# A change to a kernel

A Trainium2 kernel in Tile for eight cores. Each change is traced through the code before it is run; then its result is given, and at the end why.

## The inputs

From the reference program:

~~~python
kernel_name = 'mk_seq_preln_d1_jaxref_r4_a699bd'
~~~

The reference program's inputs, by name, type and shape, before any split over the cores:

~~~text
L0_attn_x: bfloat16 [8, 1024, 256]
L0_attn_w_qkva: bfloat16 [768, 256]
L0_attn_gamma: bfloat16 [256]
L0_ffn_router_w: bfloat16 [256, 8]
L0_ffn_w0_kernel: bfloat16 [8, 256, 1368]
L0_ffn_w1_kernel: bfloat16 [8, 256, 1368]
L0_ffn_wo_kernel: bfloat16 [8, 1368, 256]
~~~

## The kernel

This version passes the check below. Lines that stand in the diff are not repeated here, as marked.

~~~python
# ... lines 1 to 3 stand in the diff
from concourse.libnrt import (
    PhysicalAddress,
    get_dma_mask_from_physical,
    logical_to_physical_core_id,
)
F32 = mybir.dt.float32
F16 = mybir.dt.float16
BF16 = mybir.dt.bfloat16
I32 = mybir.dt.int32
U32 = mybir.dt.uint32
U16 = mybir.dt.uint16
ALU = mybir.AluOpType
ACTF = mybir.ActivationFunctionType
ET = mybir.EngineType
X = mybir.AxisListType.X
T = 1024
D = 256
H = 1368
E = 8
C = 256
KT = T // 128
HC = 11
LN_EPS = 1e-5
def input_shard_spec():
    return {"L0_attn_x": (("core_a", "core_b", "hbm"), None, None)}
def chunk_rows(c):
    return 128 if c < 10 else H - 1280
def kernel(tc, ins, outs):
    nc = tc.nc
    x_d = ins["L0_attn_x"]
    wq_d = ins["L0_attn_w_qkva"]
    gm_d = ins["L0_attn_gamma"]
    rw_d = ins["L0_ffn_router_w"]
    w0_d = ins["L0_ffn_w0_kernel"]
    w1_d = ins["L0_ffn_w1_kernel"]
    wo_d = ins["L0_ffn_wo_kernel"]
    out = outs[0]
    with (
# ... lines 42 to 47 stand in the diff
        for q in range(4):
            eng = nc.sync if q % 2 == 0 else nc.scalar
# ... lines 50 to 57 stand in the diff
        for e in range(E):
            w0 = wp.tile([128, 2, H], BF16, name="w0")
            w1 = wp.tile([128, 2, H], BF16, name="w1")
            wo = wp.tile([128, HC, D], BF16, name="wo")
            if e == 0:
                nc.vector.tensor_copy(w0[0:1, 0, 0:1], xs[0:1, 7, 0:1])
                nc.vector.tensor_copy(w0[0:1, 0, 0:1], xs[0:1, 5, 0:1])
            nc.sync.dma_start(out=w0[:], in_=w0_d[e].rearrange("(p j) h -> p j h", j=2))
            nc.sync.dma_start(out=w1[:], in_=w1_d[e].rearrange("(p j) h -> p j h", j=2))
            nc.sync.dma_start(out=wo[:, 0:10, :], in_=wo_d[e, 0:1280, :].rearrange("(c p) m -> p c m", p=128))
            nc.sync.dma_start(out=wo[0 : H - 1280, 10, :], in_=wo_d[e, 1280:H, :])
            w0s.append(w0)
            w1s.append(w1)
            wos.append(wo)
        warm = cp.tile([128, 512], BF16, name="warm")
        nc.vector.memset(warm[:], 0.0)
        one = cp.tile([128, 1], F32, name="one")
        nc.vector.memset(one[:], 1.0)
        dummy = cp.tile([128, 4], F32, name="dummy")
        nc.scalar.activation(dummy[:, 0:1], one[:], ACTF.Sigmoid)
        idb = cp.tile([128, 128], BF16, name="idb")
        nc.gpsimd.memset(idb[:], 0.0)
        nc.gpsimd.affine_select(
            out=idb[:], in_=idb[:], compare_op=ALU.not_equal, fill=1.0, base=0,
            pattern=[[-1, 128]], channel_multiplier=1,
        )
        idf = cp.tile([128, 128], F32, name="idf")
        nc.vector.tensor_copy(idf[:], idb[:])
        mhalf = cp.tile([128, KT], F32, name="mhalf")
        nc.vector.memset(mhalf[:], -0.5)
        ones256 = cp.tile([128, 128], BF16, name="ones256")
        nc.vector.memset(ones256[:], 1.0 / D)
        onesb = cp.tile([128, 128], BF16, name="onesb")
# ... lines 91 to 98 stand in the diff
        mv2 = cp.tile([128, KT, 2], F32, name="mv2")
        rstd = cp.tile([128, KT], F32, name="rstd")
        lg = cp.tile([128, KT, E], F32, name="lg")
        oh = cp.tile([128, 2, KT, E], BF16, name="oh")
        mx = cp.tile([128, KT, 8], F32, name="mx")
# ... lines 104 to 110 stand in the diff
            tc.psum_pool(name="pa", bufs=1) as pp,
        ):
            pw_ = pp.tile([128, 512], F32, name="pwarm", tag="att", bufs=4)
            for i in range(8):
                nc.tensor.matmul(pw_[:], lhsT=warm[:, 0:128], rhs=warm[:], start=True, stop=True)
            h = ap_.tile([128, KT, D], F32, name="h")
            for f in range(2):
                ks = slice(f * 4, f * 4 + 4)
                for k in range(f * 4, f * 4 + 4):
                    st = cp.tile([128, 6], F32, name=f"st{k}")
                    nc.vector.bn_stats(out=st[:], in_=xs[:, k, :])
                    nc.vector.bn_aggr(out=mv[:, k, :], in_=st[:])
                vfl = cp.tile([128, 4], F32, name=f"vfl{f}")
                nc.vector.tensor_scalar(vfl[:], mv[:, ks, 1], LN_EPS, 1e-24 / D, ALU.add, ALU.mult)
                nc.vector.tensor_tensor(vfl[:], vfl[:], mv[:, ks, 1], ALU.max)
                r1 = cp.tile([128, 4], F32, name=f"r1{f}")
                nc.gpsimd.tensor_tensor(r1[:], vfl[:], mhalf[:, 0:4], ALU.pow)
                nmr = cp.tile([128, 4], F32, name=f"nmr{f}")
                nc.vector.scalar_tensor_tensor(nmr[:], mv[:, ks, 0], -1.0, r1[:], ALU.mult, ALU.mult)
                for kk in range(4):
                    k = f * 4 + kk
                    if kk < 2:
                        nc.vector.tensor_scalar(
                            h[:, k, :], xs[:, k, :], mv[:, k, 0:1], r1[:, kk : kk + 1], ALU.subtract, ALU.mult
                        )
                    else:
                        nc.scalar.activation(
                            h[:, k, :], xs[:, k, :], ACTF.Identity, bias=nmr[:, kk : kk + 1], scale=r1[:, kk : kk + 1]
                        )
            trif = cp.tile([128, 128], F32, name="trif")
            nc.gpsimd.memset(trif[:], 1.0)
            nc.gpsimd.affine_select(
                out=trif[:], in_=trif[:], compare_op=ALU.is_gt, fill=0.0, base=0,
                pattern=[[1, 128]], channel_multiplier=-1,
            )
            trib = cp.tile([128, 128], BF16, name="trib")
# ... lines 147 to 154 stand in the diff
            nc.gpsimd.iota(io128[:], pattern=[[128, 24]], base=0, channel_multiplier=0, allow_small_or_imprecise_dtypes=True)
            nio = cp.tile([128, 128], F16, name="nio")
            nc.gpsimd.iota(nio[:], pattern=[[-1, 128]], base=0, channel_multiplier=0, allow_small_or_imprecise_dtypes=True)
            nc.gpsimd.tensor_scalar(nio[:], nio[:], 7.5, None, ALU.add)
            io1k = cp.tile([128, T], F16, name="io1k")
            nc.gpsimd.iota(io1k[:], pattern=[[1, T]], base=0, channel_multiplier=0, allow_small_or_imprecise_dtypes=True)
            wT = ap_.tile([128, 2, 3 * D], BF16, name="wT")
            for j in range(2):
                pw = pp.tile([128, 3 * D], BF16, name="pw", tag="tp", bufs=3)
# ... lines 164 to 178 stand in the diff
                for j in range(2):
                    ph = pp.tile([128, 512], F32, name="ph", tag="tp", bufs=3)
                    for kk in range(4):
                        k = f * 4 + kk
                        nc.tensor.transpose(ph[:, kk * 128 : (kk + 1) * 128], h[:, k, j::2], idf[:])
                    sl = slice(f * 512, (f + 1) * 512)
                    nc.scalar.activation(hhi[:, j, sl], ph[:], ACTF.Copy, scale=gm[:, j : j + 1])
# ... lines 186 to 198 stand in the diff
                    for src in (hhi, hlo):
                        for j in range(2):
                            nc.tensor.matmul(
                                ps[:], lhsT=wT[:, j, s * D + jj : (s + 1) * D : 2], rhs=src[:, j, sl],
                                start=(n == 0), stop=(n == 3),
# ... lines 204 to 210 stand in the diff
                    nc.scalar.activation(a[:], pa[:], ACTF.Sigmoid)
# ... lines 212 to 238 stand in the diff
                        nc.tensor.matmul(
# ... lines 240 to 247 stand in the diff
                    ec[:, :, ks].unsqueeze(3).to_broadcast([128, 2, 4, E]),
                    io8[:].unsqueeze(1).unsqueeze(1).to_broadcast([128, 2, 4, E]),
                    ALU.is_equal,
                )
                if f == 0:
                    nc.tensor.matmul(
                        pc[:].rearrange("p c k e -> p (c k e)"), lhsT=seven[:], rhs=onesb[:], start=True, stop=False, skip_group_check=True
                    )
                nc.tensor.matmul(pc[:, :, ks, :], lhsT=trib[:], rhs=oh[:, :, ks, :], start=False, stop=False, skip_group_check=True)
                for dk in range(1, 4):
                    nc.tensor.matmul(
                        pc[:, :, f * 4 + dk : f * 4 + 4, :], lhsT=onesb[:], rhs=oh[:, :, f * 4 : f * 4 + 4 - dk, :],
                        start=False, stop=(f == 1 and dk == 3), skip_group_check=True,
                    )
                if f == 0:
                    for k in range(4):
                        nc.tensor.matmul(
                            pc[:, :, 4:8, :], lhsT=onesb[:],
                            rhs=oh[:, :, k : k + 1, :].to_broadcast([128, 2, 4, E]),
                            start=False, stop=False, skip_group_check=True,
                        )
                for g in range(2):
                    pt = pp.tile([128, 2, 2, 128], F32, name="pt", tag="tp", bufs=3)
                    for u in range(2):
                        k = f * 4 + g * 2 + u
                        kk = g * 2 + u
                        for j in range(2):
                            nc.tensor.matmul(
                                pt[:, u, j, :], lhsT=idb[:], rhs=xs[:, k, j::2], start=(u == 0 and j == 0), stop=False, skip_group_check=True
                            )
                        for j in range(2):
# ... lines 279 to 285 stand in the diff
                var = cp.tile([128, 4], F32, name=f"var{f}")
                nc.vector.tensor_scalar(var[:], mv2[:, ks, 1], LN_EPS, None, ALU.add)
                nc.gpsimd.tensor_tensor(rstd[:, ks], var[:], mhalf[:, 0:4], ALU.pow)
                nm2 = cp.tile([128, 4], F32, name=f"nm2{f}")
                nc.vector.scalar_tensor_tensor(nm2[:], mv2[:, ks, 0], -1.0, rstd[:, ks], ALU.mult, ALU.mult)
                xnt = ap2.tile([128, 4, D], BF16, name="xnt")
                pxn = pp.tile([128, 2, 512], BF16, name="pxn", tag="tp", bufs=3)
                for kk in range(4):
                    k = f * 4 + kk
                    nc.scalar.activation(
                        xnt[:, kk, :], x1td[:, k, :], ACTF.Identity, bias=nm2[:, kk : kk + 1], scale=rstd[:, k : k + 1]
                    )
# ... lines 298 to 303 stand in the diff
            cnt = cp.tile([128, E], F32, name="cnt")
            nc.vector.tensor_scalar(cnt[:], pn[:], float(C), None, ALU.min)
            pos = cp.tile([128, 2, KT, E], F32, name="pos")
            nc.vector.tensor_tensor(pos[:, 0], pc[:, 0], oh[:, 0], ALU.mult)
            nc.vector.tensor_tensor(
                pos[:, 1], pc[:, 1], cnt[:].unsqueeze(1).to_broadcast([128, KT, E]), ALU.add
            )
            nc.vector.tensor_tensor(pos[:, 1], pos[:, 1], oh[:, 1], ALU.mult)
            pcs = cp.tile([128, 2 * KT], F32, name="pcs")
            nc.vector.tensor_reduce(
                out=pcs[:], in_=pos[:].rearrange("p c k e -> p (c k) e"), axis=X, op=ALU.add
            )
            B16 = 1.5 * 2 ** 27
            t16 = cp.tile([128, 2 * KT], F32, name="t16")
            nc.vector.tensor_scalar(t16[:], pcs[:], float(C) - 7.5, B16, ALU.min, ALU.add)
            pcl = cp.tile([128, 2 * KT], F32, name="pcl")
            nc.vector.tensor_scalar(pcl[:], pcs[:], float(C) - 7.5, None, ALU.min)
# ... lines 321 to 411 stand in the diff
                            ab[0:n, w, :], lhsT=wt[:, j, c * 128 : c * 128 + n], rhs=xgs[e][:, :, j],
                            start=(w == 0 and j == 0), stop=(j == 1), skip_group_check=True,
                        )
                g = mp.tile([128, C], BF16, name="g", bufs=3)
                nc.scalar.activation(g[0:n], ab[0:n, 0, :], ACTF.Gelu_apprx_tanh)
                nc.vector.tensor_tensor(hids[e][0:n, c, :], g[0:n], ab[0:n, 1, :], ALU.mult)
            def wo_(e, i):
# ... lines 419 to 461 stand in the diff
                base = arm.logical - rank
                phys = lambda r: logical_to_physical_core_id(base + r, arm.node_id_4, trn_type="TRN2")
                if rank == 0:
                    nc.sync.dma_start(out=out[0].rearrange("(k p) d -> p k d", p=128), in_=mine[:].rearrange("p (k d) -> p k d", k=KT))
                    inc = sum(bin(get_dma_mask_from_physical(phys(r), phys(0))).count("1") for r in range(1, 8))
                    cc.wait_entry_barrier(synchronizes=[every[:]])
                    cc.wait_inc(cc.sems[0], inc, acquire=[every[:]])
                    for r in range(1, 8):
                        eng = nc.sync if r % 2 else nc.scalar
                        eng.dma_start(
                            out=out[r].rearrange("(k p) d -> p k d", p=128),
                            in_=every[:, r, :].rearrange("p (k d) -> p k d", k=KT),
                        )
                else:
                    pa = PhysicalAddress.from_phys(phys(0), node_id=arm.node_id_4)
                    cc.remote_dma(
                        every[:, rank, :], mine[:], remote_sem=cc.sems[0], pid=pa.pnc, routing_id=pa.rid,
                        dma_engine_mask=get_dma_mask_from_physical(phys(rank), phys(0)),
                    )
~~~

## The check

Each version is built for the chip and then run in the instruction-level simulator with its race detector on. The run must end, and the outputs must be finite and agree with the reference within bounds. A version can fail by a data race, a semaphore race, a deadlock, NaN or inf, wrong values, a read of memory that it has not written, or a refusal by the build. The simulator fills memory that was never written with NaN and refuses most reads of bytes that still belong to an earlier tile. Tile gives a tile its slot at its first write; tiles of one tag take their slots in the order in which the code first writes them, while other ready work may be reordered; a deadlock over slots is found when the kernel is built. The race detector takes semaphore waits and drains, with what follows from them, as order. Queue order serves between TensorE's matmuls and transposes, except in the row-tile case below; on another engine it does not order a compute instruction's write after an earlier compute instruction's read, whatever the distance. It also counts as data races, when nothing orders them, two engines on one PSUM bank and 32-partition quadrant, reads included; two matmuls from different row tiles of one tiling mode into one bank and quadrant; and two Pool instructions in which different Q7 cores both read or both write the same 16 partitions, the cores being counted from each operand's start partition. A wait on an engine's compute instruction covers its earlier compute instructions. Most reads of SBUF or PSUM bytes last written under another tensor's name are refused, padding included.

## Change 1, to the kernel above

~~~diff
--- before.py
+++ after.py
@@ -1,3 +1,4 @@
+from contextlib import ExitStack
 import concourse.bass as bass
 import concourse.tile as tile
 from concourse import mybir
@@ -42,6 +43,7 @@
         tc.sbuf_pool(name="const", bufs=1) as cp,
         tc.sbuf_pool(name="wts", bufs=5) as wp,
         tc.sbuf_pool(name="big", bufs=1) as bp,
+        ExitStack() as ctx,
     ):
         xs = bp.tile([128, KT, D], BF16, name="xs")
         xr = x_d[0].rearrange("(k p) d -> p k d", p=128)
@@ -50,8 +52,8 @@
             eng.dma_start(out=xs[:, 2 * q : 2 * q + 2, :], in_=xr[:, 2 * q : 2 * q + 2, :])
         wq = bp.tile([128, 6, D], BF16, name="wq")
         nc.sync.dma_start(out=wq[:], in_=wq_d[:, :].rearrange("(c p) d -> p c d", p=128))
-        gmb = cp.tile([128, 2], BF16, name="gmb")
-        nc.scalar.dma_start(out=gmb[:], in_=gm_d[:].rearrange("(p j) -> p j", j=2))
+        gm = cp.tile([128, 2], F32, name="gm")
+        nc.gpsimd.dma_start(out=gm[:], in_=gm_d[:].rearrange("(p j) -> p j", j=2))
         rwb = cp.tile([128, 2, E], BF16, name="rwb")
         nc.scalar.dma_start(out=rwb[:], in_=rw_d[:, :].rearrange("(p j) e -> p j e", j=2))
         w0s, w1s, wos = [], [], []
@@ -91,8 +93,6 @@
         nc.vector.memset(onesb[:], 1.0)
         seven = cp.tile([128, 128], BF16, name="seven")
         nc.vector.memset(seven[:], -7.5 / 128)
-        gm = cp.tile([128, 2], F32, name="gm")
-        nc.vector.tensor_copy(gm[:], gmb[:])
         xn = bp.tile([128, T, 2], BF16, name="xn")
         x1td = bp.tile([128, KT, D], F32, name="x1td")
         mv = cp.tile([128, KT, 2], F32, name="mv")
@@ -104,7 +104,9 @@
         ix = cp.tile([128, KT, 8], U32, name="ix")
         ec = cp.tile([128, 2, KT], F32, name="ec")
         idx = cp.tile([128, E, 16], U16, name="idx")
-        tg = cp.tile([128, 2, 24], F32, name="tg")
+        tg = cp.tile([128, 3, 24], F32, name="tg")
+        sidx = cp.tile([128, 24], U32, name="sidx")
+        accd = tc.dram_tile([T + 128, D], F32, name="accd")
         with (
             tc.sbuf_pool(name="att", bufs=1) as ap_,
             tc.sbuf_pool(name="att2", bufs=2) as ap2,
@@ -147,8 +149,13 @@
             nc.gpsimd.tensor_copy(trib[:], trif[:])
             io8 = cp.tile([128, E], F32, name="io8")
             nc.gpsimd.iota(io8[:], pattern=[[1, E]], base=0, channel_multiplier=0, allow_small_or_imprecise_dtypes=True)
-            tokid = cp.tile([128, KT], F32, name="tokid")
-            nc.gpsimd.iota(tokid[:], pattern=[[128, KT]], base=0, channel_multiplier=1, allow_small_or_imprecise_dtypes=True)
+            tok2 = cp.tile([128, 2 * KT], F16, name="tok2")
+            nc.gpsimd.iota(tok2[:], pattern=[[0, 2], [128, KT]], base=0, channel_multiplier=1, allow_small_or_imprecise_dtypes=True)
+            dum = cp.tile([128, 2], F32, name="dum")
+            nc.gpsimd.iota(dum[:, 0:1], pattern=[[0, 1]], base=T, channel_multiplier=1, allow_small_or_imprecise_dtypes=True)
+            nc.gpsimd.iota(dum[:, 1:2], pattern=[[0, 1]], base=-T, channel_multiplier=-1, allow_small_or_imprecise_dtypes=True)
+            zero = cp.tile([128, D], F32, name="zero")
+            nc.gpsimd.memset(zero[:], 0.0)
             io16 = cp.tile([128, 136], F16, name="io16")
             nc.gpsimd.iota(io16[:], pattern=[[16, 136]], base=0, channel_multiplier=0, allow_small_or_imprecise_dtypes=True)
             io128 = cp.tile([128, 24], F16, name="io128")
@@ -164,15 +171,17 @@
                 for c in range(6):
                     nc.tensor.transpose(pw[:, c * 128 : (c + 1) * 128], wq[:, c, j::2], idb[:])
                 nc.scalar.copy(wT[:, j, :], pw[:])
-            prw = pp.tile([128, E], F32, name="prw", tag="att", bufs=4)
-            for j in range(2):
-                nc.tensor.matmul(prw[:], lhsT=ones256[:], rhs=rwb[:, j, :], start=(j == 0), stop=(j == 1))
-            rwc = cp.tile([128, 2, E], F32, name="rwc")
-            nc.vector.tensor_tensor(rwc[:], rwb[:], prw[:].unsqueeze(1).to_broadcast([128, 2, E]), ALU.subtract)
-            rwh = cp.tile([128, 2, E], BF16, name="rwh")
-            nc.vector.tensor_copy(rwh[:], rwc[:])
-            rwl = cp.tile([128, 2, E], BF16, name="rwl")
-            nc.vector.tensor_tensor(rwl[:], rwc[:], rwh[:], ALU.subtract)
+            xT = ap_.tile([128, 2, T], BF16, name="xT")
+            for f in range(2):
+                px = pp.tile([128, 2, 512], BF16, name="px", tag="tp", bufs=3)
+                for kk in range(4):
+                    k = f * 4 + kk
+                    for j in range(2):
+                        nc.tensor.transpose(px[:, j, kk * 128 : (kk + 1) * 128], xs[:, k, j::2], idb[:])
+                nc.scalar.copy(xT[:, :, f * 512 : (f + 1) * 512], px[:])
+            pw2 = pp.tile([128, 512], F32, name="pwarm2", tag="att", bufs=4)
+            for i in range(10):
+                nc.tensor.matmul(pw2[:], lhsT=warm[:, 0:128], rhs=xs[:, 2 * (i % 4) : 2 * (i % 4) + 2, :], start=True, stop=True)
             hhi = ap_.tile([128, 2, T], BF16, name="hhi")
             hlo = ap_.tile([128, 2, T], BF16, name="hlo")
             for f in range(2):
@@ -186,13 +195,10 @@
                     nc.vector.scalar_tensor_tensor(
                         hlo[:, j, sl], ph[:], gm[:, j : j + 1], hhi[:, j, sl], ALU.mult, ALU.subtract
                     )
-            xT = ap_.tile([128, 2, T], BF16, name="xT")
-            pz = pp.tile([128, KT, E], F32, name="pz", tag="pz", bufs=1)
-            pc = pp.tile([128, 2, KT, E], F32, name="pc", tag="att", bufs=4)
-            ylast = [None, None]
+            ys = [[None, None], [None, None]]
+            qys = []
             for f in range(2):
                 sl = slice(f * 512, (f + 1) * 512)
-                ks = slice(f * 4, f * 4 + 4)
                 def proj(s, jj):
                     ps = pp.tile([128, 512], F32, name="pj", tag="att", bufs=4)
                     n = 0
@@ -204,7 +210,6 @@
                             )
                             n += 1
                     return ps
-                ys = []
                 for jj in range(2):
                     pa = proj(2, jj)
                     a = ap2.tile([128, 512], F32, name="a")
@@ -212,27 +217,37 @@
                     pkv = proj(1, jj)
                     y = ap2.tile([128, 512], F32, name=f"y{jj}")
                     nc.vector.tensor_tensor_scan(
-                        y[:], a[:], pkv[:], 0.0 if f == 0 else ylast[jj][:, 511:512], ALU.mult, ALU.add
-                    )
-                    ylast[jj] = y
-                    ys.append(y)
+                        y[:], a[:], pkv[:], 0.0 if f == 0 else ys[0][jj][:, 511:512], ALU.mult, ALU.add
+                    )
+                    ys[f][jj] = y
                 qy = ap2.tile([128, 2, 512], F32, name="qy")
                 for jj in range(2):
                     pq = proj(0, jj)
-                    nc.vector.tensor_tensor(qy[:, jj, :], ys[jj][:], pq[:], ALU.mult)
-                px = pp.tile([128, 2, 512], BF16, name="px", tag="tp", bufs=3)
-                for kk in range(4):
-                    k = f * 4 + kk
-                    for j in range(2):
-                        nc.tensor.transpose(px[:, j, kk * 128 : (kk + 1) * 128], xs[:, k, j::2], idb[:])
-                nc.scalar.copy(xT[:, :, sl], px[:])
+                    nc.vector.tensor_tensor(qy[:, jj, :], ys[f][jj][:], pq[:], ALU.mult)
+                qys.append(qy)
+            prw = pp.tile([128, E], F32, name="prw", tag="tp", bufs=3)
+            for j in range(2):
+                nc.tensor.matmul(prw[:], lhsT=ones256[:], rhs=rwb[:, j, :], start=(j == 0), stop=(j == 1))
+            rwc = cp.tile([128, 2, E], F32, name="rwc")
+            nc.vector.tensor_tensor(rwc[:], rwb[:], prw[:].unsqueeze(1).to_broadcast([128, 2, E]), ALU.subtract)
+            rwh = cp.tile([128, 2, E], BF16, name="rwh")
+            nc.vector.tensor_copy(rwh[:], rwc[:])
+            rwl = cp.tile([128, 2, E], BF16, name="rwl")
+            nc.vector.tensor_tensor(rwl[:], rwc[:], rwh[:], ALU.subtract)
+            pz = pp.tile([128, KT, E], F32, name="pz", tag="pz", bufs=1)
+            for f in range(2):
                 for kk in range(4):
                     k = f * 4 + kk
                     for n, (j, rr) in enumerate(((0, rwh), (1, rwh), (0, rwl), (1, rwl))):
                         nc.tensor.matmul(
                             pz[:, k, :], lhsT=xT[:, j, k * 128 : (k + 1) * 128], rhs=rr[:, j, :],
-                            start=(f == 0 and kk == 0 and n == 0), stop=False, skip_group_check=True,
-                        )
+                            start=(k == 0 and n == 0), stop=False, skip_group_check=True,
+                        )
+            pc = pp.tile([128, 2, KT, E], F32, name="pc", tag="att", bufs=4)
+            for f in range(2):
+                sl = slice(f * 512, (f + 1) * 512)
+                ks = slice(f * 4, f * 4 + 4)
+                qy = qys[f]
                 for kk in range(4):
                     k = f * 4 + kk
                     for j in range(2):
@@ -240,8 +255,13 @@
                             pz[:, k, :], lhsT=qy[:, j, kk * 128 : (kk + 1) * 128], rhs=rwc[:, j, :],
                             start=False, stop=(j == 1), skip_group_check=True,
                         )
-                    nc.vector.max(out=mx[:, k, :], in_=pz[:, k, :])
-                    nc.vector.max_index(out=ix[:, k, :], in_max=mx[:, k, :], in_values=pz[:, k, :])
+                nc.vector.tensor_copy(lg[:, ks, :], pz[:, ks, :])
+                for kk in range(4):
+                    k = f * 4 + kk
+                    nc.vector.max(out=mx[:, k, :], in_=lg[:, k, :])
+                for kk in range(4):
+                    k = f * 4 + kk
+                    nc.vector.max_index(out=ix[:, k, :], in_max=mx[:, k, :], in_values=lg[:, k, :])
                 nc.vector.tensor_copy(ec[:, :, ks], ix[:, ks, 0:2].rearrange("p k c -> p c k"))
                 nc.vector.tensor_tensor(
                     oh[:, :, ks, :],
@@ -279,7 +299,11 @@
                             nc.tensor.matmul(
                                 pt[:, u, j, :], lhsT=qy[:, j, kk * 128 : (kk + 1) * 128], rhs=idf[:], start=False, stop=True, skip_group_check=True
                             )
-                        nc.scalar.copy(x1td[:, k, :].rearrange("t (p j) -> t j p", j=2), pt[:, u])
+                    nc.scalar.copy(
+                        x1td[:, f * 4 + g * 2 : f * 4 + g * 2 + 2, :].rearrange("t u (p j) -> t u j p", j=2), pt[:]
+                    )
+                    for u in range(2):
+                        k = f * 4 + g * 2 + u
                         st2 = cp.tile([128, 6], F32, name=f"su{k}")
                         nc.vector.bn_stats(out=st2[:], in_=x1td[:, k, :])
                         nc.vector.bn_aggr(out=mv2[:, k, :], in_=st2[:])
@@ -298,6 +322,8 @@
                     for j in range(2):
                         nc.tensor.transpose(pxn[:, j, kk * 128 : (kk + 1) * 128], xnt[:, kk, j::2], idb[:])
                 nc.scalar.copy(xn[:, sl, :].rearrange("p t j -> p j t"), pxn[:])
+            nc.scalar.dma_start(out=accd[0:T, :].rearrange("(k p) d -> p k d", p=128), in_=x1td[:])
+            nc.scalar.dma_start(out=accd[T : T + 128, :], in_=zero[:])
             pn = pp.tile([128, E], F32, name="pn", tag="att", bufs=4)
             for k in range(KT):
                 nc.tensor.matmul(pn[:], lhsT=onesb[:], rhs=oh[:, 0, k, :], start=(k == 0), stop=(k == KT - 1))
@@ -321,91 +347,87 @@
             ecf = ec[:].rearrange("p c k -> p (c k)")
             ec272 = cp.tile([128, 2 * KT], F32, name="ec272")
             nc.vector.tensor_scalar(ec272[:], ecf, 272.0, None, ALU.mult)
-            m16 = cp.tile([128, 2 * KT], F32, name="m16")
+            m16 = cp.tile([128, 2 * KT], F16, name="m16")
             nc.vector.scalar_tensor_tensor(m16[:], t16[:], -B16, ec272[:], ALU.add, ALU.add)
             l16 = cp.tile([128, 2 * KT], F16, name="l16")
             nc.vector.scalar_tensor_tensor(l16[:], t16[:], -B16, pcl[:], ALU.add, ALU.subtract)
+            def cmp_one_hot(out_ap, iota_ap, val, n):
+                nc.vector.tensor_tensor(
+                    out_ap, iota_ap.unsqueeze(1).to_broadcast([128, 2 * KT, n]),
+                    val[:].unsqueeze(2).to_broadcast([128, 2 * KT, n]), ALU.is_equal,
+                )
+            def times(out_ap, in_ap, val, n):
+                nc.vector.tensor_tensor(
+                    out_ap, in_ap, val.unsqueeze(2).to_broadcast([128, 2 * KT, n]), ALU.mult
+                )
             ol = cp.tile([128, 2 * KT, 16], F16, name="ol")
-            nc.vector.tensor_tensor(
-                ol[:], nio[:, 0:16].unsqueeze(1).to_broadcast([128, 2 * KT, 16]),
-                l16[:].unsqueeze(2).to_broadcast([128, 2 * KT, 16]), ALU.is_equal,
+            cmp_one_hot(ol[:], nio[:, 0:16], l16, 16)
+            times(ol[:], ol[:], tok2[:], 16)
+            om0 = cp.tile([128, 2 * KT, 34], F16, name="om0")
+            cmp_one_hot(om0[:], io16[:, 0:34], m16, 34)
+            olr = cp.tile([128, 2 * KT, 8, 16], F16, name="olr")
+            nc.vector.tensor_copy(olr[:], ol[:].unsqueeze(2).to_broadcast([128, 2 * KT, 8, 16]))
+            pidx = pp.tile([128, 34], F32, name="pidx", tag="att", bufs=4)
+            for i in range(2 * KT):
+                nc.tensor.matmul(
+                    pidx[:], lhsT=olr[:, i].rearrange("p a b -> p (a b)"), rhs=om0[:, i, :], start=(i == 0), stop=(i == 2 * KT - 1)
+                )
+            nc.vector.tensor_scalar(
+                idx[:, 0:2, :], pidx[:].rearrange("p (e c) -> p e c", c=17)[:, :, 0:16], 2.0, None, ALU.mult
             )
-            olr = cp.tile([128, 2 * KT, 8, 16], F16, name="olr")
-            nc.scalar.copy(olr[:], ol[:].unsqueeze(2).to_broadcast([128, 2 * KT, 8, 16]))
-            for b0, b1 in ((0, 34), (34, 136)):
-                nb = b1 - b0
-                om = ap_.tile([128, 2 * KT, nb], F16, name=f"om{b0}")
-                pidx = pp.tile([128, nb], F32, name="pidx", tag="att", bufs=4)
-                for i in range(2 * KT):
-                    nc.vector.tensor_scalar(
-                        om[:, i, :], io16[:, b0:b1], m16[:, i : i + 1], tokid[:, i % KT : i % KT + 1], ALU.is_equal, ALU.mult
-                    )
-                    nc.tensor.matmul(
-                        pidx[:], lhsT=olr[:, i].rearrange("p a b -> p (a b)"), rhs=om[:, i, :], start=(i == 0), stop=(i == 2 * KT - 1)
-                    )
-                nc.vector.tensor_scalar(
-                    idx[:, b0 // 17 : b1 // 17, :], pidx[:].rearrange("p (e c) -> p e c", c=17)[:, :, 0:16], 2.0, None, ALU.mult
-                )
+            om1 = cp.tile([128, 2 * KT, 102], F16, name="om1")
+            cmp_one_hot(om1[:], io16[:, 34:136], m16, 102)
             ex = cp.tile([128, KT, E], F32, name="ex")
-            nc.vector.tensor_copy(lg[:], pz[:])
             nc.vector.tensor_tensor(ex[:], lg[:], mx[:, :, 0:1].to_broadcast([128, KT, E]), ALU.subtract)
             nc.vector.tensor_tensor(ex[:], ex[:], rstd[:].unsqueeze(2).to_broadcast([128, KT, E]), ALU.mult)
             nc.scalar.activation(ex[:], ex[:], ACTF.Exp)
+            d12 = cp.tile([128, KT], F32, name="d12")
+            nc.vector.tensor_tensor(d12[:], mx[:, :, 1], mx[:, :, 0], ALU.subtract)
+            nc.vector.tensor_tensor(d12[:], d12[:], rstd[:], ALU.mult)
+            nc.scalar.activation(d12[:], d12[:], ACTF.Exp)
+            nc.scalar.activation(dummy[:, 1:2], d12[:, 0:1], ACTF.Gelu_apprx_tanh)
             es = cp.tile([128, KT], F32, name="es")
             nc.vector.tensor_reduce(out=es[:], in_=ex[:], axis=X, op=ALU.add)
             gate = cp.tile([128, 2, KT], F32, name="gate")
             nc.vector.reciprocal(gate[:, 0, :], es[:])
-            d12 = cp.tile([128, KT], F32, name="d12")
-            nc.vector.tensor_tensor(d12[:], mx[:, :, 1], mx[:, :, 0], ALU.subtract)
-            nc.vector.tensor_tensor(d12[:], d12[:], rstd[:], ALU.mult)
-            nc.scalar.activation(d12[:], d12[:], ACTF.Exp)
             nc.vector.tensor_tensor(gate[:, 1, :], d12[:], gate[:, 0, :], ALU.mult)
-            nc.scalar.activation(dummy[:, 1:2], d12[:, 0:1], ACTF.Gelu_apprx_tanh)
             B128 = 1.5 * 2 ** 30
             t128 = cp.tile([128, 2 * KT], F32, name="t128")
             nc.vector.tensor_scalar(t128[:], pcl[:], -56.0, B128, ALU.add, ALU.add)
             ec3 = cp.tile([128, 2 * KT], F32, name="ec3")
             nc.vector.tensor_scalar(ec3[:], ecf, 384.0, None, ALU.mult)
-            h128 = cp.tile([128, 2 * KT], F32, name="h128")
+            h128 = cp.tile([128, 2 * KT], F16, name="h128")
             nc.vector.scalar_tensor_tensor(h128[:], t128[:], -B128, ec3[:], ALU.add, ALU.add)
-            l128 = cp.tile([128, 2 * KT], F32, name="l128")
+            l128 = cp.tile([128, 2 * KT], F16, name="l128")
             nc.vector.scalar_tensor_tensor(l128[:], t128[:], -B128, pcl[:], ALU.add, ALU.subtract)
-            o24 = cp.tile([128, 2 * KT, 2, 24], F16, name="o24")
-            gf = gate[:].rearrange("p c k -> p (c k)")
-            ptg = pp.tile([128, 2, 24], F32, name="ptg", tag="att", bufs=4)
-            for i in range(2 * KT):
-                nc.vector.tensor_scalar(
-                    o24[:, i, 0, :], io128[:], h128[:, i : i + 1], tokid[:, i % KT : i % KT + 1], ALU.is_equal, ALU.mult
-                )
-                nc.vector.tensor_scalar(
-                    o24[:, i, 1, :], io128[:], h128[:, i : i + 1], gf[:, i : i + 1], ALU.is_equal, ALU.mult
-                )
-                oh1 = ap2.tile([128, 128], F16, name="oh1", bufs=4)
-                nc.vector.tensor_scalar(oh1[:], nio[:], l128[:, i : i + 1], None, ALU.is_equal)
-                nc.tensor.matmul(ptg[:], lhsT=oh1[:], rhs=o24[:, i], start=(i == 0), stop=(i == 2 * KT - 1))
-            nc.vector.tensor_copy(tg[:], ptg[:])
-        every = bp.tile([128, 8, KT * D], BF16, name="every")
-        mine = bp.tile([128, KT * D], BF16, name="mine")
+            o24 = cp.tile([128, 2 * KT, 3, 24], F16, name="o24")
+            cmp_one_hot(o24[:, :, 2, :], io128[:], h128, 24)
+            times(o24[:, :, 0, :], o24[:, :, 2, :], tok2[:], 24)
+            times(o24[:, :, 1, :], o24[:, :, 2, :], gate[:].rearrange("p c k -> p (c k)"), 24)
+            oh1 = cp.tile([128, 2 * KT, 128], F16, name="oh1")
+            cmp_one_hot(oh1[:], nio[:], l128, 128)
+        bp2 = ctx.enter_context(tc.sbuf_pool(name="big2", bufs=1))
+        every = bp2.tile([128, 8, KT * D], BF16, name="every")
+        mine = bp2.tile([128, KT * D], BF16, name="mine")
         with (
             tc.sbuf_pool(name="moe", bufs=2) as mp,
             tc.psum_pool(name="pm", bufs=1) as pp,
         ):
-            acc = [pp.tile([128, 2, D], F32, name=f"acc{i}") for i in range(4)]
-            xgs = []
-            for e in range(E):
-                if e % 2 == 0:
-                    xg = mp.tile([128, 512, 2], BF16, name="xg", bufs=2)
-                    nc.gpsimd.indirect_copy(
-                        xg[:], xn[:], idx[:, e : e + 2, :].rearrange("p e c -> p (e c)"), True
-                    )
-                xgs.append(xg[:, (e % 2) * C : (e % 2) * C + C, :])
+            NS = 6
+            xgs = {}
+            def gather(e):
+                xg = mp.tile([128, 512, 2], BF16, name="xg", bufs=2)
+                nc.gpsimd.indirect_copy(xg[:], xn[:], idx[:, e : e + 2, :].rearrange("p e c -> p (e c)"), True)
+                for u in range(2):
+                    xgs[e + u] = xg[:, u * C : (u + 1) * C, :]
+            gather(0)
             hids, eos_, combs = {}, {}, {}
             eot = {}
             def w01(e, c):
                 n = chunk_rows(c)
                 if c == 0:
                     hids[e] = mp.tile([128, HC, C], BF16, name="hid")
-                ab = pp.tile([128, 2, C], F32, name="ab", tag="ab", bufs=3)
+                ab = pp.tile([128, 2, C], F32, name="ab", tag="ab", bufs=4)
                 for w, wt in enumerate((w0s[e], w1s[e])):
                     for j in range(2):
                         nc.tensor.matmul(
@@ -419,43 +441,71 @@
                 hf, c = divmod(i, HC)
                 n = chunk_rows(c)
                 if i == 0:
-                    eot[e] = pp.tile([128, 2, D], F32, name="eo", tag="eo", bufs=1)
-                    eos_[e] = mp.tile([128, 2, D], BF16, name="eos")
-                    combs[e] = mp.tile([128, 2, T], BF16, name="comb")
-                    for u in range(2):
-                        nc.vector.tensor_scalar(
-                            combs[e][:, u, :], io1k[:], tg[:, 0, 3 * e + u : 3 * e + u + 1], None, ALU.is_equal
-                        )
+                    eot[e] = pp.tile([128, 2, D], F32, name="eo", tag="eo", bufs=2)
+                    eos_[e] = mp.tile([128, 2, D], F32 if e < NS else BF16, name="eos" if e < NS else "eosb")
+                    if e >= NS:
+                        combs[e] = mp.tile([128, 2, T], BF16, name="comb")
+                        for u in range(2):
+                            nc.vector.tensor_scalar(
+                                combs[e][:, u, :], io1k[:], tg[:, 0, 3 * e + u : 3 * e + u + 1], None, ALU.is_equal
+                            )
                 nc.tensor.matmul(
                     eot[e][:, hf, :], lhsT=hids[e][0:n, c, hf * 128 : (hf + 1) * 128], rhs=wos[e][0:n, c, :],
                     start=(c == 0), stop=(c == HC - 1), skip_group_check=True,
                 )
                 if c == HC - 1:
-                    nc.scalar.activation(
-                        eos_[e][:, hf, :], eot[e][:, hf, :], ACTF.Copy, scale=tg[:, 1, 3 * e + hf : 3 * e + hf + 1]
-                    )
+                    col = 3 * e + hf
+                    nc.scalar.activation(eos_[e][:, hf, :], eot[e][:, hf, :], ACTF.Copy, scale=tg[:, 1, col : col + 1])
+                    if e < NS:
+                        nc.gpsimd.indirect_dma_start(
+                            out=accd[:, :], out_offset=bass.IndirectOffsetOnAxis(ap=sidx[:, col : col + 1], axis=0),
+                            in_=eos_[e][:, hf, :], in_offset=None, compute_op=ALU.add,
+                        )
             def cmb(e, i):
                 hf, k = divmod(i, KT)
                 nc.tensor.matmul(
                     acc[k // 2][:, k % 2, :], lhsT=combs[e][:, hf, k * 128 : (k + 1) * 128], rhs=eos_[e][:, hf, :],
-                    start=(e == 0 and hf == 0 and k % 2 == 0), stop=(e == E - 1 and hf == 1), skip_group_check=True,
+                    start=(e == NS and hf == 0 and k % 2 == 0), stop=(e == E - 1 and hf == 1), skip_group_check=True,
                 )
             with tc.manual_schedule(engines={ET.PE}):
-                for e in range(E + 2):
-                    nw = nm = 0
+                for e in range(E + 1):
+                    nw = 0
                     for c in range(HC):
                         if e < E:
                             w01(e, c)
-                        if 0 <= e - 2 < E:
-                            while nm < (c + 1) * 16 // HC:
-                                cmb(e - 2, nm)
-                                nm += 1
+                        if e == 0 and c == 1:
+                            pidx1 = pp.tile([128, 102], F32, name="pidx1", tag="eo", bufs=2)
+                            for i in range(2 * KT):
+                                nc.tensor.matmul(
+                                    pidx1[:], lhsT=olr[:, i].rearrange("p a b -> p (a b)"), rhs=om1[:, i, :],
+                                    start=(i == 0), stop=(i == 2 * KT - 1),
+                                )
+                            nc.vector.tensor_scalar(
+                                idx[:, 2:8, :], pidx1[:].rearrange("p (e c) -> p e c", c=17)[:, :, 0:16], 2.0, None, ALU.mult
+                            )
+                            gather(2)
+                        if e == 0 and c == 8:
+                            ptg = pp.tile([128, 3, 24], F32, name="ptg", tag="eo", bufs=2)
+                            for i in range(2 * KT):
+                                nc.tensor.matmul(ptg[:], lhsT=oh1[:, i], rhs=o24[:, i], start=(i == 0), stop=(i == 2 * KT - 1))
+                            nc.vector.tensor_copy(tg[:], ptg[:])
+                            tmp = cp.tile([128, 24], F32, name="tmp")
+                            nc.vector.tensor_scalar(tmp[:], tg[:, 2], dum[:, 1:2], dum[:, 0:1], ALU.mult, ALU.add)
+                            nc.vector.tensor_tensor(sidx[:], tmp[:], tg[:, 0], ALU.add)
+                        if e in (1, 3) and c == 5:
+                            gather(e + 3)
                         if 0 <= e - 1 < E and c > 0:
                             while nw < c * 22 // (HC - 1):
                                 wo_(e - 1, nw)
                                 nw += 1
+                acc = [pp.tile([128, 2, D], F32, name=f"acc{i}", tag="ab", bufs=4) for i in range(4)]
+                for e in range(NS, E):
+                    for i in range(16):
+                        cmb(e, i)
+            back = bp2.tile([128, KT, D], F32, name="back")
+            nc.sync.dma_start(out=back[:], in_=accd[0:T, :].rearrange("(k p) d -> p k d", p=128))
             for k in range(KT):
-                nc.vector.tensor_tensor(mine[:, k * D : (k + 1) * D], acc[k // 2][:, k % 2, :], x1td[:, k, :], ALU.add)
+                nc.vector.tensor_tensor(mine[:, k * D : (k + 1) * D], acc[k // 2][:, k % 2, :], back[:, k, :], ALU.add)
         with tc.collective(replica_groups=[list(range(8))], shared_outs=[every[:]], sems=1) as cc:
             for arm in tc.SwitchCoreId([ET.Pool, ET.SP, ET.Activation], n=256):
                 rank = arm.logical % 8
~~~

### Trace

1. The diff, hunk by hunk.
- Imports `ExitStack` and opens `ctx` last in the outer `with`.
- `gm` is loaded straight to F32 by `nc.gpsimd`; `gmb` goes.
- `tg` grows to 3 rows; new are `sidx` (U32) and the DRAM tile `accd` [1152, 256] F32.
- `tokid` becomes `tok2` (F16); `dum` and `zero` are added.
- The `xT` transposes move up, and `pwarm2` matmuls are added (tag `att`).
- Projections for both `f` come first; then `prw` (tag `tp`), `pz`, `pc`.
- `lg` is copied from `pz` per half; `max`/`max_index` read `lg`.
- `x1td` is copied two k at a time and DMAed to `accd`.
- One-hots are batched: `om0`, `om1`, `o24`, `oh1`.
- `every`/`mine` move to pool `big2`; tag `ab` becomes 4, `eo` 2, and `acc` shares tag `ab`.
- Experts 0-5 scatter-add into `accd`; 6-7 use `cmb`. `back` replaces `x1td` in the last add.

2. `gm`. The old HWDGE load into BF16 `gmb` worked, and HWDGE cannot cast, so `gm_d` is bf16. The new load casts to F32 on `nc.gpsimd`; the Trainium skill's page on DMA gives casting to SWDGE. `gm` is written before `hhi` reads it. Closed.

3. SBUF space in the second phase. `wts`: (5472+5472+5632)*5 = 82880. `big`: 4096+3072+4096+8192 = 19456. `const`, with 32-byte padding, comes to about 26944 (olr 4096, oh1 4096, om1 3264, o24 2304, io1k 2048, om0 1088 and small ones). `big2`: 32768+4096+8192 = 45056. `moe`: xg 4096, hid 11264, g 1536, eos 4096, eosb 2048, comb 8192 = 31232. The sum is 205568 against about 212,800, so about 7,200 remain. The attention phase is 82880+19456+26944+48128 = 177408. Both fit.

4. PSUM. The first pool has att 4 + tp 3 + pz 1 = 8 banks. The second has ab 4 + eo 2 = 6, since `acc` is now inside `ab`. Fits.

5. Can `att` or `tp` lock up? `att` order: pwarm, pwarm2, 12 `pj`, pc, pn, pidx. Each `pj` is read by the activation, scan or multiply right after; only `pc` stays, with three slots left for `pn` and `pidx`. `tp`: pw, px, ph, prw, then pt and pxn, each read soon. In `att2`, `y0`, `y1` and `qy` have two bufs and two tiles live, one per f. No tile waits for a later one.

6. `pw2[:]` is [128,512], `rhs=xs[:, 2*(i%4) : 2*(i%4)+2, :]` is [128,2,256]. Is the rank difference refused? Both have 512 elements per partition; whether the builder wants equal rank is not shown. The contents of `rhs` are written by the x DMAs, and nobody reads `pw2`. A small residual risk.

7. `pz` accumulation. `start=(k == 0 and n == 0)` fires once and clears the bank; k=1..7 first write with clear bits and overwrite. The `qy` matmuls come later with `start=False` and add. `lg[:, ks, :]` is copied after the four k of the half; f=1 then writes the same bank, which Tile serializes against the copy. Final `lg` holds all eight k before `ex` reads it. `pc` still gets its start at f=0.

8. `x1td` copy: out [128,2,2,128] from `pt[:]` [128,2,2,128], partition plus three free dims; all eight transposed-sum matmuls precede it. `bn_stats` follows. Fine.

9. F16 exactness. `m16` = 272*ec plus a multiple of 16, at most 1904+256 = 2160; above 2048 F16 steps by 2, so exact. `h128` is at most 2688+256 = 2944, a multiple of 128. `l16` and `l128` are halves: pcl=-7.5 gives t=0, l=7.5 = `nio[0]`; pcl=119.5 gives 63.5, rounds to 0, l=-119.5 = `nio[127]`. Capped 248.5 gives 16-block 256 (column 16, excluded) and 128-block 256 (column 3e+2). `tok2` is p+128k, at most 1023, with pattern [2,8] matching i = c*8+k. Exact.

10. Token id moved from `om` to `ol`. `times(ol, ol, tok2)` precedes the `olr` copy; `pidx` sums tok*onehot, the same product as before. `om1` waits for `pidx1` in the second pool; `olr`, `om1`, `oh1`, `o24` are in `cp`, which stays open. So their bytes are not reused.

11. Scatter indices. `tmp = valid*(-T-p) + (T+p)`, `sidx = tmp + tok`. Valid: tok. Empty: T+p, distinct over partitions and below 1152. Are indices unique in one DMA? A token enters one expert once and dummies differ by p, so yes, which the Trainium skill's DMA page requires for accumulate. Column 3e+2 can sum several dropped tokens at p=0 and go negative before U32, but only `hf` 0 and 1 are used as columns. The two pointer scalars are both F32.

12. Do scatters lose additions to each other? The skill says an accumulate next to another access needs the earlier semaphore. Every scatter names `out=accd[:, :]`, a Tile DRAM tile, so each overlaps the initial writes, the earlier scatter and the `back` read, and Tile gives a wait for each. Rows 0..1023 come from `x1td`, 1024..1151 from `zero`, so none is unwritten. Accumulate is issued from GpSimd, the SWDGE side, F32 to F32.

13. Gathers. `xg` has 2 slots: gather(0), gather(2), then gather(4) written at e=1,c=5 while w01(1,6..10) still read xg(0). Does it wait for ever? PE is in order, and w01(1,6..10) need only xg(0); then the slot is released, and gather(4) serves w01(4,0). gather(6) likewise waits for w01(3,10). Scatters behind it on Pool only delay `eos` slots, which w01(1,·) and w01(3,·) do not need. `idx[:, 2:8]` is written before gather(2) reads it, disjoint from gather(0).

14. `eo` order: pidx1, ptg, eot[0], eot[1]... each evacuated before the second next. wo_(0) starts at e=1,c=1, after `tg` and `sidx` at e=0,c=8. `c*22//10` reaches 22 at c=10, so all 22 run, and e=8 finishes expert 7. `hid` for e needs hid(e-2), fully read in iteration e-1. The `ab` waits close the same way.

15. `acc` tiles take `ab` slots after the last w01; first writes go acc0..acc3. `start` is at e=6, hf=0, k even; odd k finds clear bits and overwrites. `eosb` and `comb` have two bufs for experts 6 and 7, both live until `cmb`. `mine` = acc + back, and `back` holds x1td plus experts 0-5. The x term is counted once.

16. Pool nesting. `big2` opens after the att pools close and before `moe`; `ctx` exits first at the end, after the collective. `back` is made in `big2` while open. Queue check: `back` sits on `nc.sync` behind the weight loads, whose slots free as experts finish; none waits on `back`.

17. Weighing: no certain fault. Residual risks are the rank of `pw2` and the exact behaviour of `dram_tile`. The riskiest new access is the chain of accumulating scatters, closed by `out=accd[:, :]` on a tracked tile with unique `sidx`. A pass is expected.

Verdict before the run: it passes the check (chance of passing: 79 in 100).

### Result

The version passed the check.

## Why change 1 passed

A near version was refused by the build:

~~~text
ValueError: Not enough space for pool "att2" with 24 kb per partition, max_allocated=0 in MemoryType.SB. There was 14.53125 kb per partition left
Pool allocated at kernel.py:125
~~~

From that version to this one:

~~~diff
--- before.py
+++ after.py
@@ -1,2 +1,3 @@
+from contextlib import ExitStack
 import concourse.bass as bass
 import concourse.tile as tile
@@ -43,4 +44,5 @@
         tc.sbuf_pool(name="wts", bufs=5) as wp,
         tc.sbuf_pool(name="big", bufs=1) as bp,
+        ExitStack() as ctx,
     ):
         xs = bp.tile([128, KT, D], BF16, name="xs")
@@ -405,6 +407,7 @@
             oh1 = cp.tile([128, 2 * KT, 128], F16, name="oh1")
             cmp_one_hot(oh1[:], nio[:], l128, 128)
-        every = bp.tile([128, 8, KT * D], BF16, name="every")
-        mine = bp.tile([128, KT * D], BF16, name="mine")
+        bp2 = ctx.enter_context(tc.sbuf_pool(name="big2", bufs=1))
+        every = bp2.tile([128, 8, KT * D], BF16, name="every")
+        mine = bp2.tile([128, KT * D], BF16, name="mine")
         with (
             tc.sbuf_pool(name="moe", bufs=2) as mp,
@@ -500,5 +503,5 @@
                     for i in range(16):
                         cmb(e, i)
-            back = bp.tile([128, KT, D], F32, name="back")
+            back = bp2.tile([128, KT, D], F32, name="back")
             nc.sync.dma_start(out=back[:], in_=accd[0:T, :].rearrange("(k p) d -> p k d", p=128))
             for k in range(KT):
~~~

With the large late tiles in `bp`, SBUF is tightest while the attention pools are open; in the passing version the second phase is the tighter one. `every` takes 32768 bytes per partition, `mine` 4096 and `back` 8192, 45056 bytes or 44 KiB in all. None is used before those pools close.

The near version made all three from `bp`, which is open from the start. Its message says `att2` wanted 24 kb with 14.53125 kb left. The 24 kb recounts: `a`, `y0` and `y1` give 12288, `qy` 8192, `xnt` 4096.

The line that keeps it right is `bp2 = ctx.enter_context(tc.sbuf_pool(name="big2", bufs=1))`, placed after the attention block. It takes the 44 KiB out of that phase: 58.53 KiB are then left before `att2` and 34.53 after. `ExitStack() as ctx` keeps the pool open through the collective.

The rule, a pool needs its full size free when it opens, comes from the message.

The kernel before the change also held `every` and `mine` in `bp`. It had no `back`, no `zero` and no batched `oh1` and `om1` in `cp`. Without `back` alone the near version would still have only 22.53 kb.

Scatter-adds stay sound because all name `accd[:, :]` and each has unique rows in `sidx`.

The trace in hindsight. The forecast was right. Step 3 decided it: 177408 bytes in the attention phase, with step 16 on where `big2` opens. Step 3 did not say that the placement is what makes that phase fit: with 45056 more it would be 222464, over the limit of about 212,800. Its `const` was only "about 26944". If the limit is about 212,800, the message implies about 27,000, so the margin in the second phase is about 7,200.

The pass settles for the check the doubt of step 6 on the rank of `pw2[:]`, and that of step 17 on `dram_tile`. Step 12 took the tracking of `accd` partly on trust. Its order on a chip was not run.

To carry over. When a change adds large tiles that are used only late, sum SBUF for each phase with every pool then open, and check that those tiles' pool opens after the early scratch pools close and stays open through the last use.
